# A change to a kernel

A Trainium2 kernel in Tile for eight cores. Each change is traced through the code before it is run; then its result is given, and at the end why.

## The inputs

From the reference program:

~~~python
kernel_name = 'mk_adaln_d1_jaxref_r4_70e246'
_drawn_inputs = setup_float32
def setup_float32(seed: int=0):
    np.random.seed(seed)
    _w = jnp.asarray
    def _L0_attn_setup():
        import jax, jax.numpy as jnp
        import numpy as np
        N_HEADS = 16
        D_MODEL = 256
        SEQ_LEN = 512
        BATCH = 4
        key = jax.random.key(0)
        k1, k2, k3 = jax.random.split(key, 3)
        std = 1.0 / np.sqrt(D_MODEL)
        x = jax.random.normal(k1, (BATCH, SEQ_LEN, D_MODEL), dtype=jnp.float32)
        w_qkv = std * jax.random.normal(k2, (D_MODEL, 3 * D_MODEL), dtype=jnp.float32)
        w_o = std * jax.random.normal(k3, (D_MODEL, D_MODEL), dtype=jnp.float32)
        return {'x': x, 'w_qkv': w_qkv, 'w_o': w_o}
    _L0_attn_in = _L0_attn_setup()
    def _L0_ffn_setup():
        import jax, jax.numpy as jnp
        import numpy as np
        N_EXPERTS = 8
        TOP_K = 2
        D_MODEL = 256
        HIDDEN = 1024
        ROUTED_H = 256
        BATCH, SEQ = (2, 1024)
        key = jax.random.key(0)
        ks = jax.random.split(key, 8)
        std = 0.02
        return {'x': jax.random.normal(ks[0], (BATCH, SEQ, D_MODEL), dtype=jnp.float32), 'w12': std * jax.random.normal(ks[1], (N_EXPERTS, 2 * ROUTED_H, D_MODEL), dtype=jnp.float32), 'w3': std * jax.random.normal(ks[2], (N_EXPERTS, D_MODEL, ROUTED_H), dtype=jnp.float32), 'shared_w1': std * jax.random.normal(ks[3], (HIDDEN, D_MODEL), dtype=jnp.float32), 'shared_w2': std * jax.random.normal(ks[4], (HIDDEN, D_MODEL), dtype=jnp.float32), 'shared_w3': std * jax.random.normal(ks[5], (D_MODEL, HIDDEN), dtype=jnp.float32), 'router_w': std * jax.random.normal(ks[6], (N_EXPERTS, D_MODEL), dtype=jnp.float32), 'expert_bias': jnp.zeros((N_EXPERTS,), dtype=jnp.float32)}
    _L0_ffn_in = _L0_ffn_setup()
    _L0_c = _w((lambda *s: np.random.randn(*s).astype(np.float32) * 0.05)(8, 256))
    _L0_wmod = _w((lambda *s: np.random.randn(*s).astype(np.float32) * 0.05)(256, 6 * 256) * 256 ** (-0.5))
    _d = {'L0_attn_x': _L0_attn_in['x'], 'L0_attn_w_qkv': _L0_attn_in['w_qkv'], 'L0_attn_w_o': _L0_attn_in['w_o'], 'L0_ffn_w12': _L0_ffn_in['w12'], 'L0_ffn_w3': _L0_ffn_in['w3'], 'L0_ffn_shared_w1': _L0_ffn_in['shared_w1'], 'L0_ffn_shared_w2': _L0_ffn_in['shared_w2'], 'L0_ffn_shared_w3': _L0_ffn_in['shared_w3'], 'L0_ffn_router_w': _L0_ffn_in['router_w'], 'L0_ffn_expert_bias': _L0_ffn_in['expert_bias'], 'L0_c': _L0_c, 'L0_wmod': _L0_wmod}
    _x0 = _d['L0_attn_x']
    _d['L0_attn_x'] = jax.random.normal(jax.random.fold_in(jax.random.key(0), 1), (8, 1024, 256), dtype=_x0.dtype)
    del _x0
    return _d
def setup_float32(seed=0):
    import zlib
    import numpy as np
    out = dict(_drawn_inputs(seed))
    spreads = {'L0_ffn_expert_bias': (0.0, 0.8)}
    factors = {'L0_ffn_w12': 8.0,
     'L0_ffn_w3': 8.0,
     'L0_ffn_shared_w1': 6.794,
     'L0_ffn_shared_w2': 6.728,
     'L0_ffn_shared_w3': 6.709,
     'L0_ffn_router_w': 8.0}
    for name, (base, spread) in spreads.items():
        noise = np.random.default_rng([zlib.crc32(name.encode()), seed]).standard_normal(out[name].shape)
        drawn = base * np.exp(spread * noise) if base else spread * noise
        out[name] = jnp.asarray(drawn.astype(out[name].dtype))
    for name, factor in factors.items():
        out[name] = (out[name] * factor).astype(out[name].dtype)
    return out
def setup_inputs():
    return {k: jnp.asarray(v).astype(jnp.bfloat16) for k, v in setup_float32(0).items()}
~~~

## The kernel

This version passes the check below.

~~~python
from collections import deque
from concourse import mybir
import concourse.bass as bass
BF = mybir.dt.bfloat16
F32 = mybir.dt.float32
U32 = mybir.dt.uint32
ALU = mybir.AluOpType
AF = mybir.ActivationFunctionType
AX = mybir.AxisListType
CORES = ("core_a", "core_b", "hbm")
W = 2304
def input_shard_spec():
    return {
        "L0_attn_x": (CORES, None, None),
        "L0_c": (CORES, None),
        "L0_ffn_w12": (CORES, None, None),
        "L0_ffn_w3": (CORES, None, None),
        "L0_ffn_shared_w1": (CORES, None),
        "L0_ffn_shared_w2": (CORES, None),
        "L0_ffn_shared_w3": (None, CORES),
    }
def kernel(tc, ins, outs):
    nc = tc.nc
    out = outs[0]
    x_d = ins["L0_attn_x"]
    c_d = ins["L0_c"]
    wqkv_d, wo_d = ins["L0_attn_w_qkv"], ins["L0_attn_w_o"]
    w12_d, w3_d = ins["L0_ffn_w12"], ins["L0_ffn_w3"]
    s1_d, s2_d, s3_d = ins["L0_ffn_shared_w1"], ins["L0_ffn_shared_w2"], ins["L0_ffn_shared_w3"]
    rw_d, eb_d, wmod_d = ins["L0_ffn_router_w"], ins["L0_ffn_expert_bias"], ins["L0_wmod"]
    V, S, G, T = nc.vector, nc.scalar, nc.gpsimd, nc.tensor
    ALLC = [list(range(8))]
    with tc.sbuf_pool(name="const", bufs=1) as cp, tc.sbuf_pool(name="work", bufs=3) as wp, \
            tc.sbuf_pool(name="pt", bufs=6) as ptp, tc.sbuf_pool(name="hb", bufs=3) as hbp, \
            tc.tile_pool(name="dram", bufs=1, space=bass.MemoryType.DRAM) as dp, \
            tc.psum_pool(name="ps_sc", bufs=2) as ps_sc, tc.psum_pool(name="ps_o", bufs=1) as ps_o, \
            tc.psum_pool(name="ps_m", bufs=3) as ps_m, \
            tc.manual_schedule(engines={mybir.EngineType.PE, mybir.EngineType.Activation, mybir.EngineType.Pool, mybir.EngineType.DVE}):
        x_sb = cp.tile([128, 8, 256], BF, name="x_sb")
        xv = x_d[0, :, :].rearrange("(t p) d -> p t d", p=128)
        cT = cp.tile([128, 2], BF, name="cT")
        wmod = cp.tile([128, 2, 1536], BF, name="wmod")
        wmv = wmod_d[:, :].rearrange("(k p) n -> p k n", p=128)
        wqkv = cp.tile([128, 2, 16, 48], BF, name="wqkv")
        wn = cp.tile([128, 4, 256], BF, name="wn")
        wn3 = cp.tile([128, 2, 256], BF, name="wn3")
        ws1 = cp.tile([128, 256], BF, name="ws1")
        ws2 = cp.tile([128, 256], BF, name="ws2")
        ws3 = cp.tile([128, 2, 128], BF, name="ws3")
        rw = cp.tile([8, 256], BF, name="rw")
        eb = cp.tile([128, 8], BF, name="eb")
        wo = cp.tile([128, 2, 256], BF, name="wo")
        nc.sync.dma_start(out=x_sb[:, 0:2, :], in_=xv[:, 0:2, :])
        nc.scalar.dma_start(out=cT[:], in_=c_d[0, :].rearrange("(k p) -> p k", p=128))
        nc.sync.dma_start(out=x_sb[:, 2:8, :], in_=xv[:, 2:8, :])
        nc.scalar.dma_start(out=wmod[:, :, 0:512], in_=wmv[:, :, 0:512])
        nc.sync.dma_start(out=wqkv[:], in_=wqkv_d[:, :].rearrange("(k p) (h c) -> p k h c", p=128, h=16))
        nc.sync.dma_start(out=wn[:], in_=w12_d[0, :, :].rearrange("(a p) d -> p a d", p=128))
        nc.sync.dma_start(out=wn3[:], in_=w3_d[0, :, :].rearrange("(a p) d -> p a d", p=128))
        nc.sync.dma_start(out=ws1[:], in_=s1_d[:, :])
        nc.sync.dma_start(out=ws2[:], in_=s2_d[:, :])
        nc.sync.dma_start(out=ws3[:], in_=s3_d[:, :].rearrange("(a p) h -> p a h", p=128))
        nc.sync.dma_start(out=wmod[:, :, 512:1536], in_=wmv[:, :, 512:1536])
        nc.sync.dma_start(out=wo[:], in_=wo_d[:, :].rearrange("(k p) n -> p k n", p=128))
        nc.sync.dma_start(out=rw[:], in_=rw_d[:, :])
        nc.sync.dma_start(out=eb[:], in_=eb_d[:].partition_broadcast(128))
        warm = cp.tile([128, 512], BF, name="warm")
        V.memset(warm[:], 0.0)
        neghalf = cp.tile([128, 2], F32, name="neghalf")
        G.memset(neghalf[:], -0.5)
        ident = cp.tile([128, 128], BF, name="ident")
        G.affine_select(out=ident[:], in_=warm[:, 0:128], pattern=[[-1, 128]], base=0, channel_multiplier=1,
                        compare_op=ALU.not_equal, fill=1.0)
        tload = cp.tile([128, 1], F32, name="tload")
        S.activation(tload[:], warm[:, 0:1], AF.Exp)
        z = cp.tile([128, 8, 256], BF, name="z")
        hT = cp.tile([128, 2, 1024], BF, name="hT", tag="hT")
        wqp = cp.tile([128, 2, 16, 32], BF, name="wqp")
        wkp = cp.tile([128, 2, 16, 32], BF, name="wkp")
        VO = cp.tile([128, 8, 16, 17], BF, name="VO")
        QT = cp.tile([128, 4, 1024], BF, name="QT", tag="QT")
        KT = cp.tile([128, 4, 1024], BF, name="KT")
        AT = cp.tile([128, 2, 1024], BF, name="AT")
        x1 = cp.tile([128, 8, 256], F32, name="x1")
        h2T = cp.tile([128, 2, 1024], BF, name="h2T")
        modc = cp.tile([128, 8], F32, name="modc")
        gabs = cp.tile([128, 512], F32, name="gabs")
        gbc = cp.tile([128, 512], BF, name="gbc")
        wsh = cp.tile([128, W], BF, name="wsh")
        wall = cp.tile([128, 8, W], BF, name="wall")
        gB = [cp.tile([128, 8, 256], BF, name=f"gB{i}") for i in range(2)]
        g_d = dp.tile([4, 8, 256], BF, name="g_d")
        identf = cp.tile([128, 128], F32, name="identf")
        iota8 = cp.tile([128, 2, 8], F32, name="iota8")
        G.memset(wqp[:, :, :, 16:32], 0.0)
        G.memset(wkp[:, :, :, 16:32], 0.0)
        kb = cp.tile([128, 1], F32, name="kb")
        G.memset(kb[:], 0.0)
        for j in range(4):
            G.affine_select(out=kb[:], in_=kb[:], pattern=[[0, 1]], base=-32 * j - 16, channel_multiplier=1,
                            compare_op=ALU.not_equal, fill=1.0)
        sel = cp.tile([128, 4, 128], BF, name="sel")
        G.affine_select(out=sel[:], in_=warm[:].rearrange("p (g c) -> p g c", g=4), pattern=[[128, 4], [1, 128]],
                        base=-16, channel_multiplier=-32, compare_op=ALU.not_equal, fill=1.0)
        mT = cp.tile([128, 1024], BF, name="mT")
        G.memset(mT[:], 0.0)
        bones = cp.tile([128, 4], F32, name="bones")
        G.memset(bones[:], 1.0)
        G.affine_select(out=bones[:], in_=bones[:], pattern=[[-32, 4]], base=0, channel_multiplier=1, compare_op=ALU.is_ge, fill=0.0)
        G.affine_select(out=bones[:], in_=bones[:], pattern=[[32, 4]], base=31, channel_multiplier=-1, compare_op=ALU.is_ge, fill=0.0)
        G.tensor_copy(identf[:], ident[:])
        for e in range(8):
            G.memset(iota8[:, :, e:e + 1], float(e))
        pwm = ps_m.tile([128, 512], F32, name="pwm", tag="m")
        for _ in range(18):
            T.matmul(pwm[:], warm[:, 0:128], warm[:], start=True, stop=True)
        sF = cp.tile([128, 2], F32, name="sF")
        S.activation(sF[:], cT[:], AF.Exp, scale=-1.0)
        for k in range(2):
            S.copy(wqp[:, k, :, 0:16], wqkv[:, k, :, 0:16])
            S.copy(wkp[:, k, :, 0:16], wqkv[:, k, :, 16:32])
        V.tensor_scalar_add(sF[:], sF[:], 1.0)
        V.reciprocal(sF[:], sF[:])
        V.tensor_tensor(out=sF[:], in0=sF[:], in1=cT[:], op=ALU.mult)
        sT = cp.tile([128, 2, 2], BF, name="sT")
        V.tensor_copy(sT[:, 0, :], sF[:])
        V.tensor_tensor(out=sT[:, 1, :], in0=sF[:], in1=sT[:, 0, :], op=ALU.subtract)
        def mod_cols(cols, base):
            pm = ps_m.tile([128, 512], F32, name="pm", tag="m")
            for i, col in enumerate(cols):
                for k in range(2):
                    T.matmul(pm[:, i:i + 1], wmod[:, k, col:col + 128], sT[:, 0, k:k + 1], start=(k == 0), stop=(k == 1))
            V.tensor_copy(modc[:, base:base + 2], pm[:, 0:2])
            V.tensor_scalar_add(modc[:, base + 2:base + 4], pm[:, 2:4], 1.0)
        def ln_stats(src, tp):
            mv = wp.tile([128, 2, 2], F32, name="mv", bufs=4)
            for u in range(2):
                st = wp.tile([128, 6], F32, name="st")
                V.bn_stats(out=st[:], in_=src[:, 2 * tp + u, :])
                V.bn_aggr(out=mv[:, u, :], in_=st[:])
            rs = wp.tile([128, 2], F32, name="rs", bufs=4)
            G.tensor_scalar(out=rs[:], in0=mv[:, :, 1], scalar1=1e-5, scalar2=None, op0=ALU.add)
            G.tensor_tensor(out=rs[:], in0=rs[:], in1=neghalf[:], op=ALU.pow)
            return mv, rs
        lns = {}
        def ln1(tp):
            mv, rs = lns[tp]
            for u in range(2):
                t = 2 * tp + u
                V.tensor_scalar(out=z[:, t, :], in0=x_sb[:, t, :], scalar1=mv[:, u, 0:1], scalar2=rs[:, u:u + 1],
                                op0=ALU.subtract, op1=ALU.mult)
        def proj_t(zt, hdst):
            pt = ps_m.tile([128, 2, 256], BF, name="pt", tag="m")
            for u in range(2):
                for k in range(2):
                    T.transpose(pt[:, k, 128 * u:128 * u + 128], zt[:, u, 128 * k:128 * k + 128], ident[:])
            for k in range(2):
                V.tensor_scalar(out=hdst[:, k, :], in0=pt[:, k, :], scalar1=modc[:, 2 + k:3 + k],
                                scalar2=modc[:, k:k + 1], op0=ALU.mult, op1=ALU.add)
        def proj_qk(hsrc, g, mrows, qdst, kdst, k_act):
            pq = ps_m.tile([128, 2, 256], F32, name="pq", tag="m")
            if mrows is not None:
                T.matmul(pq[:].rearrange("p i q -> p (i q)"), warm[:, 0:128], warm[:], start=True, stop=True)
            for i, wsrc in enumerate((wqp, wkp)):
                for k in range(2):
                    T.matmul(pq[:, i, :], wsrc[:, k, 4 * g:4 * g + 4, :].rearrange("p h c -> p (h c)"),
                             hsrc[:, k, :], start=(k == 0), stop=(k == 1 and (i == 1 or mrows is None)))
                if i == 0 and mrows is not None:
                    T.matmul(pq[:, 0, :], sel[:, g, :], mrows, start=False, stop=True)
            V.tensor_copy(qdst, pq[:, 0, :])
            if k_act:
                S.activation(kdst, pq[:, 1, :], AF.Identity, bias=kb[:])
            else:
                V.tensor_scalar(out=kdst, in0=pq[:, 1, :], scalar1=kb[:], scalar2=None, op0=ALU.add)
        def proj_v(b):
            pv = ps_m.tile([128, 2, 16, 16], F32, name="pv", tag="m")
            if b:
                T.matmul(pv[:].rearrange("p u h c -> p (u h c)"), warm[:, 0:128], warm[:], start=True, stop=True)
            for u in range(2):
                t = 2 * b + u
                for k in range(2):
                    T.matmul(pv[:, u], hT[:, k, 128 * t:128 * t + 128], wqkv[:, k, :, 32:48],
                             start=(k == 0), stop=(k == 1))
            if b:
                V.tensor_copy(VO[:, 2 * b:2 * b + 2, :, 0:16].rearrange("p t h c -> p (t h) c"),
                              pv[:].rearrange("p t h c -> p (t h) c"))
            else:
                S.copy(VO[:, 2 * b:2 * b + 2, :, 0:16].rearrange("p t h c -> p (t h) c"),
                       pv[:].rearrange("p t h c -> p (t h) c"))
        def proj(b):
            ts = slice(256 * b, 256 * b + 256)
            proj_t(z[:, 2 * b:2 * b + 2, :], hT[:, :, ts])
            yield 270, 1000
            for g in range(4):
                proj_qk(hT[:, :, ts], g, mT[:, ts], QT[:, g, ts], KT[:, g, ts], False)
                yield 655, 0
            proj_v(b)
            yield 525, 0
        def gram():
            pgs = []
            for wsrc in (wqp, wkp):
                pg = ps_m.tile([128, 4, 128], F32, name="pgr", tag="m")
                for g in range(4):
                    for k in range(2):
                        w = wsrc[:, k, 4 * g:4 * g + 4, :].rearrange("p h c -> p (h c)")
                        T.matmul(pg[:, g, :], w, w, start=(k == 0), stop=(k == 1))
                pgs.append(pg)
            return pgs
        def bound(pgs):
            gq = x1[:, 0:2, :].rearrange("p a d -> p (a d)").rearrange("p (g c) -> p g c", g=4)
            V.tensor_tensor(out=gq.rearrange("p g (j c) -> p g j c", j=4), in0=pgs[0][:].rearrange("p g (j c) -> p g j c", j=4),
                            in1=bones[:, None, :, None].to_broadcast([128, 4, 4, 32]), op=ALU.mult)
            V.tensor_tensor(out=gq, in0=gq, in1=pgs[1][:], op=ALU.mult)
            yield
            rr = wp.tile([128, 4], F32, name="rr", bufs=1)
            V.tensor_reduce(out=rr[:], in_=gq, axis=AX.X, op=ALU.add)
            pm = ps_m.tile([128, 512], F32, name="pmx", tag="m")
            for c in range(4):
                T.matmul(pm[0:1, 128 * c:128 * c + 128], modc[:, c:c + 1], identf[:], start=True, stop=True)
            yield
            pn = ps_m.tile([128, 512], F32, name="pnx", tag="m")
            for g in range(4):
                T.matmul(pn[0:1, 4 * g:4 * g + 4], rr[:, g:g + 1], bones[:], start=True, stop=True)
            aa = wp.tile([1, 8], F32, name="aa", bufs=1)
            V.tensor_reduce(out=aa[:, 0:2], in_=pm[0:1, :].rearrange("p (i c) -> p i c", i=2), axis=AX.X, op=ALU.max,
                            apply_absolute_value=True)
            V.tensor_tensor(out=aa[:, 2:3], in0=aa[:, 0:1], in1=aa[:, 1:2], op=ALU.add)
            V.tensor_tensor(out=aa[:, 3:4], in0=aa[:, 2:3], in1=aa[:, 2:3], op=ALU.mult)
            V.tensor_reduce(out=aa[:, 4:5], in_=pn[0:1, 0:16], axis=AX.X, op=ALU.max)
            V.tensor_tensor(out=aa[:, 5:6], in0=aa[:, 3:4], in1=aa[:, 3:4], op=ALU.mult)
            fi = cp.tile([1, 1], mybir.dt.int32, name="fi")
            V.tensor_scalar(out=fi[:], in0=aa[:, 4:5], scalar1=aa[:, 5:6], scalar2=75.0 ** 2 / 256.0, op0=ALU.mult, op1=ALU.is_ge)
            flags.append(fi[0:1, 0:1])
        def row_max():
            flat = x1[:].rearrange("p t d -> p (t d)")
            msk, mrow = flat[:, 0:1920], flat[:, 1920:2048].rearrange("p (h t) -> p h t", t=8)
            nm = AT[:, 0, 0:128].rearrange("p (h t) -> p h t", t=8)
            zz, hh = h2T[:, 0, 0:512].rearrange("p (u d) -> p u d", u=2), h2T[:, 0, 512:1024].rearrange("p (k n) -> p k n", k=2)
            qs = h2T[:, 1, 0:512].rearrange("p (g q) -> p g q", g=4)
            G.memset(msk, 0.0)
            G.affine_select(out=msk, in_=msk, pattern=[[-1, 1920]], base=896, channel_multiplier=1, compare_op=ALU.is_ge, fill=-1e30)
            with tc.For_i(0, 4, 1) as b:
                xs = wp.tile([128, 2, 256], BF, name="xs", tag="at")
                V.tensor_copy(xs[:], x_sb[:, bass.ds(2 * b, 2), :])
                mv, rs = ln_stats(xs, 0)
                for u in range(2):
                    V.tensor_scalar(out=zz[:, u, :], in0=xs[:, u, :], scalar1=mv[:, u, 0:1], scalar2=rs[:, u:u + 1],
                                    op0=ALU.subtract, op1=ALU.mult)
                proj_t(zz, hh)
                for g in range(4):
                    proj_qk(hh, g, None, QT[:, g, bass.ds(256 * b, 256)], KT[:, g, bass.ds(256 * b, 256)], False)
            with tc.For_i(0, 8, 1) as t:
                V.tensor_copy(qs, QT[:, :, bass.ds(128 * t, 128)])
                for h in range(16):
                    g, j = h // 4, h % 4
                    sc = ps_sc.tile([128, 1024], F32, name="scm", tag="sc")
                    for k0 in range(0, 1024, 512):
                        T.matmul(sc[:, k0:k0 + 512], qs[32 * j:32 * j + 32, g, :],
                                 KT[32 * j:32 * j + 32, g, k0:k0 + 512], start=True, stop=True)
                    V.tensor_tensor(out=sc[:], in0=sc[:], in1=msk[:, bass.ds(896 - 128 * t, 1024)], op=ALU.add)
                    V.tensor_reduce(out=mrow[:, h, bass.ds(t, 1)], in_=sc[:], axis=AX.X, op=ALU.max)
            V.tensor_scalar_mul(nm, mrow, -1.0)
            for t in range(8):
                pmt = ps_m.tile([16, 128], BF, name="pmt", tag="m")
                T.transpose(pmt[:], nm[:, :, t], ident[:])
                V.tensor_copy(mT[0:16, 128 * t:128 * t + 128], pmt[:])
            for g in range(4):
                proj_qk(hT[:, :, 0:256], g, mT[:, 0:256], QT[:, g, 0:256], KT[:, g, 0:256], False)
        lns[0] = ln_stats(x_sb, 0)
        lns[1] = ln_stats(x_sb, 1)
        mod_cols([0, 128, 256, 384], 0)
        ln1(0)
        def weights():
            blocks = []
            for k in range(2):
                for a in range(4):
                    blocks.append((wn[:, a, 128 * k:128 * k + 128], 512 * k + 128 * a))
            for hc in range(2):
                for a in range(2):
                    blocks.append((wn3[:, a, 128 * hc:128 * hc + 128], 1024 + 256 * hc + 128 * a))
            for k in range(2):
                blocks.append((ws1[:, 128 * k:128 * k + 128], 1536 + 128 * k))
            for k in range(2):
                blocks.append((ws2[:, 128 * k:128 * k + 128], 1792 + 128 * k))
            for a in range(2):
                blocks.append((ws3[:, a, :], 2048 + 128 * a))
            for q in range(0, 18, 12):
                nb = min(12, 18 - q)
                pw = ps_sc.tile([128, 2048], BF, name="pwt", tag="sc")
                for i in range(nb):
                    T.transpose(pw[:, 128 * i:128 * i + 128], blocks[q + i][0], ident[:])
                c0 = blocks[q][1]
                S.copy(wsh[:, c0:c0 + 128 * nb], pw[:, 0:128 * nb])
                yield 330, 0
            with tc.collective(replica_groups=ALLC, shared_outs=[wall[:]], sems=1) as cc:
                cc.remote_dma_broadcast_einops(wall[:], wsh[:], remote_sem=cc.sems[0], repeat="R p f -> S p R f")
                cc.wait_inc(cc.sems[0], 16, acquire=[wall[:]])
        gb2 = cp.tile([128, 256], BF, name="gb2")
        rwT = cp.tile([128, 2, 8], F32, name="rwT")
        sB = cp.tile([128, 2, 2, 128], BF, name="sB")
        G.tensor_copy(sB[:].rearrange("p a k n -> p (a k) n"),
                      sT[:].rearrange("p a (k o) -> p (a k) o", o=1).to_broadcast([128, 4, 128]))
        def gating():
            mod_cols([768, 896, 1024, 1152], 4)
            yield 250, 0
            pg = ps_m.tile([128, 512], F32, name="pg", tag="m")
            for i, col in enumerate([512, 1280]):
                for q in range(4):
                    T.matmul(pg[:, 256 * i:256 * i + 256], sB[:, q // 2, q % 2, :], wmod[:, q % 2, col:col + 256],
                             start=(q == 0), stop=(q == 3))
            sg = x1[:, 6:8, :].rearrange("p a d -> p (a d)")
            V.tensor_scalar(out=sg, in0=pg[:], scalar1=0.0, scalar2=2.0, op0=ALU.is_ge, op1=ALU.mult)
            V.tensor_scalar_add(sg, sg, -1.0)
            S.activation(gabs[:], pg[:], AF.Abs)
            yield 1050, 700
            V.scalar_tensor_tensor(out=gbc[:], in0=gabs[:], scalar=0.25, in1=sg, op0=ALU.max, op1=ALU.mult)
            yield 0, 700
            V.tensor_tensor(out=wo[:], in0=wo[:], in1=gbc[:, None, 0:256].to_broadcast([128, 2, 256]), op=ALU.mult)
            V.tensor_scalar_mul(gb2[:], gbc[:, 256:512], 0.5)
            yield 0, 0
            pr = ps_m.tile([128, 2, 8], BF, name="pr", tag="m")
            for k in range(2):
                T.transpose(pr[:, k, :], rw[:, 128 * k:128 * k + 128], ident[0:8, 0:8])
            V.tensor_copy(rwT[:], pr[:])
            poolq.append(fold())
            yield 100, 0
        def fold():
            for r in range(0, 8, 2):
                V.tensor_tensor(out=wall[:, r:r + 2, 2048:2304], in0=wall[:, r:r + 2, 2048:2304],
                                in1=gb2[:, None, :].to_broadcast([128, 2, 256]), op=ALU.mult)
                yield
            for r in range(8):
                w3 = wall[:, r, 1024:1536].rearrange("p (i d) -> p i d", i=2)
                V.tensor_tensor(out=w3, in0=w3, in1=gb2[:, None, :].to_broadcast([128, 2, 256]), op=ALU.mult)
                yield
        steps = [(b, g, ktp) for b in range(4) for g in range(4) for ktp in range(b + 1)]
        tiles, po, ats = {}, {}, {}
        def qk(s, half=None):
            b, g, ktp = s
            diag = ktp == b
            halves = (0, 1) if half is None else (half,)
            scs = {a: ps_sc.tile([128, 2, 512], F32, name="sc", tag="sc") for a in halves}
            for kk in range(2):
                kt = 2 * ktp + kk
                q0 = 256 * b + (128 if diag and kk else 0)
                n = 256 * b + 256 - q0
                for a in halves:
                    for j in (2 * a, 2 * a + 1):
                        T.matmul(scs[a][:, j % 2, 256 * kk:256 * kk + n], KT[32 * j:32 * j + 32, g, 128 * kt:128 * kt + 128],
                                 QT[32 * j:32 * j + 32, g, q0:q0 + n], start=True, stop=True)
            ncol = 384 if diag else 512
            for a in halves:
                p = ptp.tile([128, 2, 512], BF, name="ptile", tag="pt")
                S.activation(p[:, :, 0:ncol], scs[a][:, :, 0:ncol], AF.Exp, scale=1.0 / 16.0)
                if diag:
                    pd = p[:].rearrange("p j (a c) -> p j a c", c=256)[:, :, :, 0:128]
                    G.affine_select(out=pd, in_=pd, pattern=[[0, 2], [0, 2], [1, 128]],
                                    base=0, channel_multiplier=-1, compare_op=ALU.is_ge, fill=0.0)
                tiles.setdefault(s, []).append(p)
        def pv(s):
            b, g, ktp = s
            diag = ktp == b
            first = ktp == 0
            if first:
                po[b, g] = ps_o.tile([128, 2, 4, 17], F32, name="po", tag="o")
                if b not in ats:
                    ats[b] = wp.tile([128, 2, 256], BF, name="at")
            o, ps = po[b, g], tiles.pop(s)
            for j in range(4):
                for kk in range(2):
                    kt = 2 * ktp + kk
                    for u in range(2):
                        if diag and kk and u == 0:
                            continue
                        c0 = 256 * kk + (128 * u if not (diag and kk) else 0)
                        T.matmul(o[:, u, j, :], ps[j // 2][:, j % 2, c0:c0 + 128], VO[:, kt, 4 * g + j, :],
                                 start=first, stop=(kt == 2 * b + u), skip_group_check=True)
                        first = False
            if diag:
                at = ats[b]
                rc = wp.tile([128, 2, 4], F32, name="rc")
                V.reciprocal(rc[:], o[:, :, :, 16])
                V.tensor_tensor(out=at[:, :, 64 * g:64 * g + 64].rearrange("p u (j d) -> p u j d", j=4),
                                in0=o[:, :, :, 0:16],
                                in1=rc[:].rearrange("p u (j o) -> p u j o", o=1).to_broadcast([128, 2, 4, 16]),
                                op=ALU.mult)
        gT3 = cp.tile([128, 256], BF, name="gT3")
        G.memset(gT3[:], 0.0)
        def post(b):
            at = ats[b]
            cs = slice(256 * b, 256 * b + 256)
            yield 0, 900
            pa = ps_m.tile([128, 2, 256], BF, name="pa", tag="m")
            for u in range(2):
                for k in range(2):
                    T.transpose(pa[:, k, 128 * u:128 * u + 128], at[:, u, 128 * k:128 * k + 128], ident[:])
            V.tensor_copy(AT[:, :, cs], pa[:])
            yield 330, 1200
            pw = ps_m.tile([128, 2, 256], F32, name="pw", tag="m")
            for u in range(2):
                t = 2 * b + u
                for k in range(2):
                    T.matmul(pw[:, u, :], AT[:, k, 128 * t:128 * t + 128], wo[:, k, :], start=(k == 0), stop=(k == 1))
            V.tensor_tensor(out=x1[:, 2 * b:2 * b + 2, :], in0=pw[:], in1=x_sb[:, 2 * b:2 * b + 2, :], op=ALU.add)
            mv, rs = ln_stats(x1, b)
            yield 525, 3800
            zf = wp.tile([128, 2, 256], F32, name="zf", bufs=2)
            for u in range(2):
                V.tensor_scalar(out=zf[:, u, :], in0=x1[:, 2 * b + u, :], scalar1=mv[:, u, 0:1], scalar2=rs[:, u:u + 1],
                                op0=ALU.subtract, op1=ALU.mult)
            yield 0, 1900
            pt = ps_m.tile([128, 2, 256], F32, name="ptf", tag="m")
            for u in range(2):
                for k in range(2):
                    T.transpose(pt[:, k, 128 * u:128 * u + 128], zf[:, u, 128 * k:128 * k + 128], identf[:])
            h2f = wp.tile([128, 2, 256], F32, name="h2f", bufs=2)
            for k in range(2):
                V.tensor_scalar(out=h2f[:, k, :], in0=pt[:, k, :], scalar1=modc[:, 6 + k:7 + k],
                                scalar2=modc[:, 4 + k:5 + k], op0=ALU.mult, op1=ALU.add)
                if st["tail"]:
                    S.activation(h2T[:, k, cs], pt[:, k, :], AF.Identity, scale=modc[:, 6 + k:7 + k], bias=modc[:, 4 + k:5 + k])
            if not st["tail"]:
                G.tensor_copy(h2T[:, :, cs], h2f[:])
            bulk.append(ffn(b, 0))
            yield 660, 3000
            pl = ps_m.tile([128, 2, 8], F32, name="pl", tag="m")
            for u in range(2):
                for k in range(2):
                    T.matmul(pl[:, u, :], h2f[:, k, 128 * u:128 * u + 128], rwT[:, k, :], start=(k == 0), stop=(k == 1))
            sc8 = wp.tile([128, 2, 8], F32, name="sc8")
            S.activation(sc8[:], pl[:], AF.Tanh, scale=0.5)
            yield 270, 600
            V.tensor_scalar(out=sc8[:], in0=sc8[:], scalar1=0.5, scalar2=0.5, op0=ALU.mult, op1=ALU.add)
            bi = wp.tile([128, 2, 8], F32, name="bi")
            V.tensor_tensor(out=bi[:], in0=sc8[:], in1=eb[:, None, :].to_broadcast([128, 2, 8]), op=ALU.add)
            mx = wp.tile([128, 2, 8], F32, name="mx")
            ix = wp.tile([128, 2, 8], U32, name="ix")
            for u in range(2):
                V.max_with_indices(out_max=mx[:, u, :], out_indices=ix[:, u, :], in_=bi[:, u, :])
            ixf = wp.tile([128, 2, 2], F32, name="ixf")
            V.tensor_copy(ixf[:], ix[:, :, 0:2])
            m0 = wp.tile([128, 2, 8], F32, name="m0")
            m1 = wp.tile([128, 2, 8], F32, name="m1")
            V.tensor_tensor(out=m0[:], in0=iota8[:], in1=ixf[:, :, 0:1].to_broadcast([128, 2, 8]), op=ALU.is_equal)
            V.tensor_tensor(out=m1[:], in0=iota8[:], in1=ixf[:, :, 1:2].to_broadcast([128, 2, 8]), op=ALU.is_equal)
            V.tensor_tensor(out=m0[:], in0=m0[:], in1=m1[:], op=ALU.add)
            ga = wp.tile([128, 2, 8], BF, name="ga")
            V.tensor_tensor(out=ga[:], in0=m0[:], in1=sc8[:], op=ALU.mult)
            yield 0, 3400
            pgt = ps_m.tile([8, 256], BF, name="pgt", tag="m")
            for u in range(2):
                T.transpose(pgt[:, 128 * u:128 * u + 128], ga[:, u, :], ident[:])
            gT = wp.tile([8, 256], BF, name="gT") if b < 3 else gT3[0:8, :]
            V.tensor_copy(gT[:], pgt[:])
            if b < 3:
                nc.sync.dma_start(out=g_d[b, :, :], in_=gT[:])
                nc.sync.dma_start(out=gB[b % 2][:], in_=g_d[b, :, :].partition_broadcast(128))
                yield 100, 5000
            else:
                yield 100, 400
                for e in range(0, 8, 2):
                    pgb = ps_m.tile([128, 2, 256], F32, name="pgb", tag="m")
                    for i in range(2):
                        T.matmul(pgb[:, i, :], ident[:, e + i:e + i + 1].to_broadcast([128, 128]), gT3[:], start=True, stop=True)
                    S.copy(gB[b % 2][:, e:e + 2, :], pgb[:])
                    yield 270, 0
            xq.extend((b, r) for r in range(8))
            prefetch(2)
            bulk.append(ffn(b, 1))
            bulk.append(ffn(b, 2))
        mine = cp.tile([128, 8, 256], BF, name="mine")
        every = cp.tile([128, 4, 8, 512], BF, name="every")
        xgs, xq, live = {}, deque(), [0]
        def gated(b, r):
            xg = hbp.tile([128, 2, 256], BF, name="xg", bufs=4)
            G.tensor_tensor(out=xg[:], in0=h2T[:, :, 256 * b:256 * b + 256],
                            in1=gB[b % 2][:, None, r, :].to_broadcast([128, 2, 256]), op=ALU.mult)
            xgs[b, r] = xg
        def prefetch(n):
            while xq and live[0] < n:
                gated(*xq.popleft())
                live[0] += 1
        def final_sum(py, b, u0, u1):
            ts = slice(2 * b + u0, 2 * b + u1)
            V.tensor_tensor(out=mine[:, ts, :], in0=py[:, u0:u1, :], in1=x1[:, ts, :], op=ALU.add)
        def send(b, u0, u1):
            ts = slice(2 * b + u0, 2 * b + u1)
            dst = every[:, b, :, 256 * u0:256 * u1]
            with tc.collective(replica_groups=ALLC, shared_outs=[dst], sems=1) as cc:
                cc.remote_dma_broadcast_einops(dst, mine[:, ts, :].rearrange("p t d -> p (t d)"),
                                               remote_sem=cc.sems[0], repeat="R p f -> S p R f")
                cc.wait_inc(cc.sems[0], 16, acquire=[dst])
            for u in range(u0, u1):
                t0 = 256 * b + 128 * u
                nc.sync.dma_start(out=out[:, t0:t0 + 128, :].rearrange("r p d -> p r d"), in_=every[:, b, :, 256 * u:256 * u + 256])
        def ffn(b, kind):
            cs = slice(256 * b, 256 * b + 256)
            hh = hbp.tile([128, 8, 256], BF, name="hh8", bufs=2)
            def cols_of(n):
                if kind:
                    r, i = 4 * (kind - 1) + n // 2, n % 2
                    if i == 0:
                        prefetch(3)
                        live[0] -= 1
                    return r, [[512 * k + 256 * h + 128 * i for k in range(2)] for h in range(2)], xgs[b, r]
                return n, [[1536 + 256 * h + 128 * k for k in range(2)] for h in range(2)], h2T[:, :, cs]
            def first_layer(ph, n):
                r, cols, second = cols_of(n)
                for h in range(2):
                    for k in range(2):
                        T.matmul(ph[:, h, :], wall[:, r, cols[h][k]:cols[h][k] + 128], h2T[:, k, cs] if h == 0 else second[:, k, :],
                                 start=(k == 0), stop=(k == 1))
            n = 0
            while n < 8:
                if st["tail"] and n in (0, 3, 6):
                    ph = ps_sc.tile([128, 2, 2, 256], F32, name="ph2", tag="sc")
                    first_layer(ph[:, 0], n)
                    first_layer(ph[:, 1], n + 1)
                    sl = hbp.tile([128, 2, 256], BF, name="sl", bufs=2)
                    S.activation(sl[:], ph[:, :, 0, :], AF.Silu)
                    V.scalar_tensor_tensor(out=hh[:, n:n + 2, :], in0=sl[:], scalar=2.0, in1=ph[:, :, 1, :], op0=ALU.mult, op1=ALU.mult)
                    n += 2
                    yield 1050, 0
                    continue
                ph = ps_m.tile([128, 2, 256], F32, name="ph", tag="m")
                if st["b"] < 2:
                    T.matmul(ph[:].rearrange("p i q -> p (i q)"), warm[:, 0:128], warm[:], start=True, stop=True)
                first_layer(ph, n)
                if st["tail"]:
                    sl = hbp.tile([128, 256], BF, name="sl1", tag="th")
                    S.activation(sl[:], ph[:, 0, :], AF.Silu)
                    V.scalar_tensor_tensor(out=hh[:, n, :], in0=sl[:], scalar=2.0, in1=ph[:, 1, :], op0=ALU.mult, op1=ALU.mult)
                    n += 1
                    yield 525, 0
                    continue
                th = hbp.tile([128, 256], BF, name="th", tag="th")
                S.activation(th[:], ph[:, 0, :], AF.Tanh, scale=0.5)
                uu = hbp.tile([128, 256], BF, name="uu")
                V.scalar_tensor_tensor(out=uu[:], in0=th[:], scalar=1.0, in1=ph[:, 0, :], op0=ALU.add, op1=ALU.mult)
                V.tensor_tensor(out=hh[:, n, :], in0=uu[:], in1=ph[:, 1, :], op=ALU.mult)
                n += 1
                yield 525, 0
            def out_part():
                py = ps_m.tile([128, 2, 256], F32, name="py", tag="m")
                for u in range(2):
                    if u and kind == 2 and b == 3:
                        py = ps_m.tile([128, 2, 256], F32, name="py", tag="m")
                    out_u(py, u)
                    yield 1050, 0
                ts = slice(2 * b, 2 * b + 2)
                if kind < 2:
                    V.tensor_tensor(out=x1[:, ts, :], in0=py[:], in1=x1[:, ts, :], op=ALU.add)
                elif b < 3:
                    final_sum(py, b, 0, 2)
                    yield None
                    send(b, 0, 2)
            def out_u(py, u):
                for n in range(8):
                    w = wall[:, n, 2048:2304]
                    if kind:
                        r, i = 4 * (kind - 1) + n // 2, n % 2
                        w = wall[:, r, 1024 + 256 * i:1280 + 256 * i]
                    T.matmul(py[:, u, :], hh[:, n, 128 * u:128 * u + 128], w, start=(n == 0), stop=(n == 7))
                if kind == 2 and b == 3:
                    final_sum(py, b, u, u + 1)
                    send(b, u, u + 1)
            outq.append([2, out_part()])
        chain, bulk, poolq, outq = deque(), deque(), deque(), deque()
        st = dict(tail=False, now=0.0, acc=0.0, ready=0.0)
        def step_chain():
            try:
                cost, delay = next(chain[0])
            except StopIteration:
                chain.popleft()
                cost, delay = 0, 0
            st["now"] += cost
            st["acc"] -= cost
            st["ready"] = st["now"] + delay
        def step_bulk():
            q = bulk
            if outq and (outq[0][0] <= 0 or not bulk):
                q = outq
            try:
                r = next(q[0] if q is bulk else q[0][1])
                if r is None:
                    q[0][0] = 5
                    q.append(q.popleft())
                cost = r[0] if r else 0
                if q is bulk:
                    for o in outq:
                        o[0] -= 1
            except StopIteration:
                q.popleft()
                cost = 0
            st["now"] += cost
            st["acc"] -= cost
        def fill(budget):
            st["acc"] += budget
            while st["acc"] > 0:
                if chain and st["ready"] <= st["now"]:
                    step_chain()
                elif bulk or outq:
                    step_bulk()
                else:
                    st["acc"] = 0.0
        def finish(gen):
            while gen in bulk:
                step_bulk()
        def dummies(n):
            pd = ps_m.tile([128, 512], F32, name="pdm", tag="m")
            for _ in range(n):
                T.matmul(pd[:], warm[:, 0:128], warm[:], start=True, stop=True)
        def tick():
            while chain and st["ready"] <= st["now"]:
                step_chain()
        def attend():
            n = len(steps)
            qk(steps[0])
            dummies(3)
            for i in range(n):
                b = steps[i][0]
                st["b"] = b
                t0 = st["now"]
                split = b < 2
                if i + 1 < n:
                    if steps[i + 1][0] != b:
                        finish(gens[b + 1])
                    qk(steps[i + 1], 0 if split else None)
                    st["now"] += 400
                    tick()
                if i > 0:
                    pv(steps[i - 1])
                    if b != steps[i - 1][0]:
                        chain.append(post(b - 1))
                    st["now"] += 500
                    tick()
                if split and i + 1 < n:
                    qk(steps[i + 1], 1)
                if poolq and i > 7:
                    try:
                        next(poolq[0])
                    except StopIteration:
                        poolq.popleft()
                a0 = st["now"]
                fill((1200,1300,1300,1300)[b])
                if split and st["now"] - a0 < 600:
                    dummies(3)
                st["now"] = max(st["now"], t0 + 1900)
                tick()
            pv(steps[n - 1])
            st["b"] = 4
        flags = []
        t0 = slice(0, 256)
        pgs = gram()
        bd = bound(pgs)
        next(bd)
        proj_t(z[:, 0:2, :], hT[:, :, t0])
        next(bd)
        wgen = weights()
        next(wgen)
        for _ in bd:
            pass
        for g in range(3):
            proj_qk(hT[:, :, t0], g, None, QT[:, g, t0], KT[:, g, t0], True)
        G.memset(VO[:, :, :, 16:17], 1.0)
        ln1(1)
        for _ in wgen:
            pass
        proj_qk(hT[:, :, t0], 3, None, QT[:, 3, t0], KT[:, 3, t0], True)
        proj_v(0)
        flag = nc.values_load(flags[0], min_val=0, max_val=1)
        dummies(8)
        with tc.If(flag != 0, preferred_fallthrough_block=False):
            row_max()
        gens = {b: proj(b) for b in range(1, 4)}
        bulk.append(gens[1])
        def rest():
            lns[2] = ln_stats(x_sb, 2)
            yield 0, 1500
            ln1(2)
            yield 0, 0
            lns[3] = ln_stats(x_sb, 3)
            yield 0, 1500
            ln1(3)
            yield 0, 0
        chain.append(gating())
        st["ready"] = st["now"] + 2500
        chain.append(rest())
        bulk.append(gens[2])
        bulk.append(gens[3])
        attend()
        chain.append(post(3))
        st["tail"] = True
        while chain or bulk or outq:
            if chain and (st["ready"] <= st["now"] or not (bulk or outq)):
                step_chain()
            else:
                step_bulk()
~~~

## The check

Each version is built for the chip and then run in the instruction-level simulator with its race detector on. The run must end, and the outputs must be finite and agree with the reference within bounds. A version can fail by a data race, a semaphore race, a deadlock, NaN or inf, wrong values, a read of memory that it has not written, or a refusal by the build. The simulator fills memory that was never written with NaN and refuses most reads of bytes that still belong to an earlier tile. Tile gives a tile its slot at its first write; tiles of one tag take their slots in the order in which the code first writes them, while other ready work may be reordered; a deadlock over slots is found when the kernel is built.

## Change 1, to the kernel above

~~~diff
--- before.py
+++ after.py
@@ -189,8 +189,6 @@
                        pv[:].rearrange("p t h c -> p (t h) c"))
         def proj(b):
             ts = slice(256 * b, 256 * b + 256)
-            proj_t(z[:, 2 * b:2 * b + 2, :], hT[:, :, ts])
-            yield 270, 1000
             for g in range(4):
                 proj_qk(hT[:, :, ts], g, mT[:, ts], QT[:, g, ts], KT[:, g, ts], False)
                 yield 655, 0
@@ -389,7 +387,7 @@
         def post(b):
             at = ats[b]
             cs = slice(256 * b, 256 * b + 256)
-            yield 0, 900
+            yield 0, (900, 900, 900, 2000)[b]
             pa = ps_m.tile([128, 2, 256], BF, name="pa", tag="m")
             for u in range(2):
                 for k in range(2):
@@ -668,6 +666,7 @@
             pass
         proj_qk(hT[:, :, t0], 3, None, QT[:, 3, t0], KT[:, 3, t0], True)
         proj_v(0)
+        proj_t(z[:, 2:4, :], hT[:, :, 256:512])
         flag = nc.values_load(flags[0], min_val=0, max_val=1)
         dummies(8)
         with tc.If(flag != 0, preferred_fallthrough_block=False):
@@ -678,11 +677,15 @@
             lns[2] = ln_stats(x_sb, 2)
             yield 0, 1500
             ln1(2)
-            yield 0, 0
+            yield 0, 800
+            proj_t(z[:, 4:6, :], hT[:, :, 512:768])
+            yield 270, 0
             lns[3] = ln_stats(x_sb, 3)
             yield 0, 1500
             ln1(3)
-            yield 0, 0
+            yield 0, 800
+            proj_t(z[:, 6:8, :], hT[:, :, 768:1024])
+            yield 270, 0
         chain.append(gating())
         st["ready"] = st["now"] + 2500
         chain.append(rest())
~~~

### Trace

1. The hunks, in order.
 - `proj(b)` loses `proj_t(z[:, 2*b:2*b+2, :], hT[:, :, ts])` and its `yield 270, 1000`. This touches hT (bf16 [128, 2, 1024]), one "m" PSUM tile per call, and the trace-time counters `now` and `acc`.
 - `post(b)` changes its first delay to a tuple indexed by b.
 - `proj_t(z[:, 2:4, :], hT[:, :, 256:512])` is added after `proj_v(0)`.
 - `rest()` gains `proj_t` for hT columns 512:768 and 768:1024, each after a `yield 0, 800` and followed by `yield 270, 0`.

2. `post`: b runs 0 to 3 and the tuple has four entries, so every index is valid. Only the delay of post(3) changes, from 900 to 2000. The delay is an emission hint and touches no data.

3. Early `proj_t` for block 1. It reads z tiles 2 and 3, which `ln1(1)` writes a few lines above, after `lns[1] = ln_stats(x_sb, 1)`. It reads modc columns 0 to 3, which `mod_cols([0, 128, 256, 384], 0)` writes. The operands are the same as in the old call: transposes of bf16 into a bf16 PSUM tile, then VectorE reads PSUM with two [128, 1] fp32 scalars. Inside the If, `row_max` writes zz and hh in h2T, QT, KT, AT, x1 and mT. It only reads `hT[:, :, 0:256]`. So hT 256:512 is written before `proj(1)` is first stepped. This place closes.

4. Blocks 2 and 3. Who writes hT 512:768 now? Only `rest()`, on `chain`. Who reads it? `proj(2)`, on `bulk`, through `proj_qk(hT[:, :, ts], g, ...)`. The two queues advance separately: `fill` takes the chain only if `st["ready"] <= st["now"]`, and otherwise calls `step_bulk()`. No line makes `proj(2)` follow `rest()`. The question is whether the counters happen to keep the order, so the loop is run by hand.

5. Start: now = 0, acc = 0, ready = 2500, chain = [gating, rest], bulk = [gens[1], gens[2], gens[3]].
 - i=0: after qk, now = 400. `fill(1200)` gives acc 1200. proj(1) g=0: now 1055, acc 545. g=1: now 1710, acc -110. The floor `t0 + 1900` gives now = 1900, below 2500.
 - i=1: now 2300, then after pv 2800. tick: gating's `250, 0` gives now 3050, acc -360; `1050, 700` gives now 4100, acc -1410, ready 4800. fill: acc -210, no step. now stays 4100.

6. i=2: now 4500, then 5000. tick: gating's `0, 700` gives ready 5700. fill: acc 990. proj(1) g=2: now 5655, acc 335. 5700 is still ahead, so g=3: now 6310, acc -320. The end tick runs gating's `0, 0`, then `100, 0` (now 6410, acc -420), then StopIteration pops gating. Next it runs the first piece of rest, `ln_stats(x_sb, 2)`, with `yield 0, 1500`, so ready = 7910.

7. i=3: t0 = 6410. `steps[4]` has b=1, so `finish(gens[1])` runs proj_v(1): now 6935, acc -945. One more step ends the generator and pops it, so bulk[0] is now gens[2]. qk gives now 7335; pv gives 7835. The tick does nothing, as 7910 > 7835. `fill(1200)` gives acc = 255, which is positive. The chain is not ready by 75, and outq is empty, so `step_bulk()` calls `next(gens[2])`.

8. The first statement of proj(2) is now `proj_qk(hT[:, :, ts], 0, ...)` with ts = 512:768. At that point rest has emitted only ln_stats for tile pair 2. Neither `ln1(2)` nor its `proj_t` has been emitted. The hT columns written so far are 0:256 and 256:512.

9. Could the old code have met the same early step with z? There, the 270 charged by proj(1) leaves acc at -380 after i=0, -480 after the fill of i=1, -690 after i=2 and -1215 after finish. The fill of i=3 then ends at -15, so no bulk step is taken. The floor then brings now to 8390, past that version's ready of 7990, and ln1(2) is emitted first. Removing the 270 moves acc from -15 to 255. This accounts for the earlier version passing.

10. Could dependency tracking still put the write first? Tile's dependencies come from the access history in trace order. When the matmul is traced, no earlier write of hT 512:768 exists, so there is no read-after-write edge. The later `proj_t` becomes a write after read and waits behind the matmul. PE and VectorE are also under `tc.manual_schedule`. Nothing in the printed code initialises hT: the memsets cover wqp, wkp, kb, mT, bones, VO, gT3 and others, but not hT.

11. After the step: now 8490, acc -400. The end tick emits ln1(2), ready 9290. In i=4, now reaches 9390 and a tick emits `proj_t` for 512:768. So groups 1 to 3 of proj(2) can read written data, but group 0 has been consumed. `QT[:, 0, 512:768]` and `KT[:, 0, 512:768]` come from the unwritten bytes and are never recomputed, since row_max runs earlier and only under its flag.

12. Remaining places. The added tiles share "m" (bufs=3); each is evacuated by VectorE inside `proj_t` itself, so no slot is held across a yield and no slot cycle appears. SBUF does not grow. No semaphore or collective line changes. Proj(3) has the same unguarded order, but block 2 is met first.

13. Forecast. The emission order is fixed Python arithmetic, so the fault occurs on every run: the PE streams hT columns 512:768 into the q and k projections of group 0 before anything has written them. The simulator's fill is NaN, and that would spread through QT and KT to the output, but the unwritten read comes first. The version should fail by a read of never-written memory.

Verdict before the run: it reads memory that it has not written, or goes out of bounds (chance of passing: 4 in 100).

### Result

The version read memory that it had not written, or went out of bounds.

~~~text
concourse.bass_interp.WorkerFailure: Worker process crashed during simulation: 1 (exit code 1), 4 (exit code 1), 5 (exit code 1), 6 (exit code 1)
Worker 1 raised RuntimeError: Attempt to read data for sbuf tensor hT_156 (id: 23) accessed memory that's uninitialized
(The other workers' errors are in this exception's `raised`, and on stderr.)
~~~

## Trying a fix

Steps 4 and 7 to 10 found it: `hT_156` in the message is `hT`, read by group 0 of `proj(2)` before `rest()` writes columns 512:768. Each projection must be queued after its transpose, `proj(3)` too, and `finish` must reach one not yet queued.

~~~diff
--- before.py
+++ after.py
@@ -603,6 +603,9 @@
                     st["acc"] = 0.0
         def finish(gen):
-            while gen in bulk:
-                step_bulk()
+            while gen.gi_frame is not None:
+                if gen in bulk:
+                    step_bulk()
+                else:
+                    step_chain()
         def dummies(n):
             pd = ps_m.tile([128, 512], F32, name="pdm", tag="m")
@@ -680,4 +683,5 @@
             yield 0, 800
             proj_t(z[:, 4:6, :], hT[:, :, 512:768])
+            bulk.append(gens[2])
             yield 270, 0
             lns[3] = ln_stats(x_sb, 3)
@@ -686,10 +690,9 @@
             yield 0, 800
             proj_t(z[:, 6:8, :], hT[:, :, 768:1024])
+            bulk.append(gens[3])
             yield 270, 0
         chain.append(gating())
         st["ready"] = st["now"] + 2500
         chain.append(rest())
-        bulk.append(gens[2])
-        bulk.append(gens[3])
         attend()
         chain.append(post(3))
~~~

Neither generator can start before its `hT` columns are written. Counted through the loop, `gens[2]` is queued at i=4 and `gens[3]` at i=5, both before `post(0)` queues any `ffn`, so the bulk order stays. Both end by i=9, ahead of their deadlines. The risk is shifted pacing against `fold()`: `ffn(0, 0)` starts at i=10, and its output part comes after the four folds end at i=11. No tile is added. Chance of passing: 88 in 100.

The patched version passed the check.

The run confirms that the patched order passes the check; it was not run on a chip. The patch cures the fault and keeps the change's moved transposes. It gives up projection work at i=3: `bulk` is empty there, so `dummies(3)` fills. The new `step_chain()` branch in `finish` is not reached, so it is unproven. The order of `fold()` writes to `wall` before `ffn` reads still rests on counters and could be guarded too.

## Why change 1 failed

Python emission order is program order, and `rest()` on `chain` and `gens[2]` and `gens[3]` on `bulk` are ordered only by counters. Before the change, the write and its reads stood in one generator, `proj(b)`, so the counters could not part them.

A chip would be harmed, by the code: `QT` and `KT` for group 0, columns 512:768, would be computed from leftover bytes and never redone after that (not run).

The trace in hindsight. The forecast was right, and for the right cause. Steps 7 and 8 decided it, and step 9's account of the earlier version also recounts. The result settles that an unwritten part of `hT` is read; the message names neither the reading instruction nor the columns, and the counters give group 0 of `proj(2)`. Step 12 is right that no line guards the order for `proj(3)`, but there the counters keep it: the end tick of i=5, at now 12600 against ready 12090, emits the `proj_t` for 768:1024 while `proj(2)` still has its `proj_v` to emit. The patched version guards both, since `rest()` queues each generator only after its `proj_t`.

To carry over. When a producer moves from its consumer's generator to another queue advanced by cost counters, queue the consumer only after the write, or replay the counters, including the removed yield's cost, and check that the write is emitted before the first read.
